# A change to a kernel

A Trainium2 kernel in raw Bass. Each change is traced through the code before it is run; then its result is given, and at the end why.

## The inputs

The reference program's inputs, by name, type and shape:

~~~text
x: float32 [128, 64, 128]
ctx_1024: float32 [128, 64, 128]
mask_BxS2_bf0: bool [128, 64]
L0_xattn_Wq: float32 [128, 1024]
L0_xattn_Wk: float32 [128, 1024]
L0_xattn_Wv: float32 [128, 1024]
L0_xattn_Wo: float32 [1024, 128]
L0_xattn_bo: float32 [128]
L0_ffn_ln_g: float32 [128]
L0_ffn_ln_b: float32 [128]
L0_ffn_rW: float32 [128, 8]
L0_ffn_rb: float32 [8]
L0_ffn_W1: float32 [8, 128, 256]
L0_ffn_b1: float32 [8, 256]
L0_ffn_W2: float32 [8, 256, 128]
L0_ffn_b2: float32 [8, 128]
~~~

## The kernel

This version passes the check below. Parts that the changes do not touch are left out, as marked.

~~~python
from contextlib import ExitStack
import concourse.bass as bass
from concourse import mybir
F32 = mybir.dt.float32
F32R = mybir.dt.float32r
BF16 = mybir.dt.bfloat16
U8 = mybir.dt.uint8
I32 = mybir.dt.int32
ALU = mybir.AluOpType
ACT = mybir.ActivationFunctionType
AX_X = mybir.AxisListType.X
P = 128
LN_EPS = 1e-5
NEG = -3.3895313892515355e38
TILE = 256
PAD_TOKEN = 20000.0
RING = 5
def pair_units(i):
    t, v, k, o = ([f"{u}{i}{a}" for a in range(n)] for u, n in (("T", 2), ("V", 2), ("K", 4), ("O", 2)))
    p = [f"P{i}"] if i % 2 == 0 else []
    routing = {2: ["RZ"], 3: ["RX"]}.get(i, [])
    return p + [v[0], k[0], t[0], k[1], t[1]] + routing + [k[2], k[3], v[1]] + o + (["RL"] if i == 2 else [])
ORDER = [name for i in range(4) for name in pair_units(i)]
ORDER_START = ["P2"] + [f"K{i}{a}" for i in (2, 3) for a in range(4)]
ORDER_FIRST = [name for name in ORDER if name[0] != "R" and name not in ("T00", "T01", "O00", "O01")]
ORDER_LAST = [name for name in ORDER if name not in ORDER_START]
ORDER_TAIL = ["T00", "T01", "O00", "O01", "RZ", "RL", "RX"]
assert len(ORDER) % RING == 0 and ORDER[-RING:] == ORDER_FIRST[-RING:]
def unit_owner(name):
    if name[0] == "P":
        return (2, 1)
    if name[0] in "KVO":
        return (1, 0)
    return {"T": (1, 0), "RZ": (1, 0), "RL": (0, 1), "RX": (0, 1)}[name if name[0] == "R" else "T"]
def total(order, who=None):
    return len(order) if who is None else sum(unit_owner(name)[who] for name in order)
class Group:
    def __init__(self, order, previous, base):
        self.order, self.previous, self.base = order, previous, base
        earlier = [] if previous is None else ORDER_START if order is ORDER_FIRST else ORDER_START + ORDER_FIRST
        self.phase = (len(earlier) + (len(ORDER_LAST) if order is ORDER_TAIL else 0)) % RING
    def count(self, who, n):
        return self.base(who) + total(self.order[:n], who)
    def done(self, name, who=None):
        return self.count(who, self.order.index(name) + 1)
    def freed(self, name):
        n = self.order.index(name) - RING
        if n < 0 and self.previous is None:
            return None
        before = self.order[n] if n >= 0 else self.previous[n]
        who = 1 if unit_owner(before)[1] else 0
        if n >= 0:
            return who, self.count(who, n + 1)
        return who, self.base(who) - (total(self.previous[n + 1:], who) if n < -1 else 0)
    def bank(self, name):
        return (self.phase + self.order.index(name)) % RING
def xattn_ffn_kernel(nc, x, ctx_in, mask, Wq, Wk, Wv, Wo, bo, ln_g, ln_b, rW, rb, W1, b1, W2, b2, out):
    B, S, D = x.shape
    INNER = Wq.shape[1]
    DH = 64
    H = INNER // DH
    E, _, HF = W1.shape
    FC = HF // P
    NP = B * S // P
    GP = 4
    NG = NP // GP
    TG = GP * P
    NTOK = B * S
    REGION = NTOK + TILE
    NB_MAX = NTOK // TILE
    NT = 2 * NTOK // TILE + E
    HS = S // 2
    assert S == 64 and D == P and H == 16 and E == 8 and FC == 2 and NG == 16 and NT % 8 == 0
    x_t = x.rearrange("(n two) s d -> (two s) n d", two=2)
    c_t = ctx_in.rearrange("(n two) s d -> (two s) n d", two=2)
    out_t = out.rearrange("(n two) s d -> (two s) n d", two=2)
    CONSTS = 8 + 2 * E + 3 + 4
    TAB_NEXT, TAB_ALL = 1, 19
    with ExitStack() as es:
        def sb(name, shape, dt=F32):
            return es.enter_context(nc.sbuf_tensor(name, shape, dt))
        def sem(name):
            return es.enter_context(nc.semaphore(name))
# ... lines 84 to 86 left out
        SUB = 2 * P
        zT = [sb(f"zT{i}", [P, SUB]) for i in range(2)]
        cTh = [sb(f"cTh{i}", [P, SUB], F32R) for i in range(2)]
        cTl = [sb(f"cTl{i}", [P, SUB], F32R) for i in range(2)]
        Ah = sb("Ah", [P, H, D], F32R)
        Al = sb("Al", [P, H, D], F32R)
# ... lines 93 to 160 left out
        def part(*shape):
            n = 1
            for d in shape:
                n *= d
            cols = flat[:, cursor[0]:cursor[0] + n]
            cursor[0] += n
            assert cursor[0] <= H * TG
            if len(shape) == 1:
                return cols
            names = "abc"[:len(shape)]
            return cols.rearrange(f"p ({' '.join(names)}) -> p {' '.join(names)}",
                                  **dict(zip(names[1:], shape[1:])))
        TJ = TILE // P
# ... lines 174 to 178 left out
        DEEP = 4
# ... lines 180 to 188 left out
        w_r = [Ah[:, 4 * i:4 * i + 4, :].rearrange("p h d -> p (h d)") for i in range(DEEP)]
        z_hi = [c[:, :] for c in (*cTh, *cTl)]
        z_lo = [Al[:, 2 * i:2 * i + 2, :].rearrange("p h d -> p (h d)") for i in range(DEEP)]
        w_b = [sb(f"w_b{i}", [3, D], BF16) for i in range(DEEP)]
# ... lines 193 to 198 left out
        mask_rows = nc.dram_tensor("mask_rows", [2, NP, S], U8, kind="Internal").ap()
        slots = nc.dram_tensor("slots", [REGION * E + TILE, D + 2], F32, kind="Internal").ap()
        mixed = nc.dram_tensor("mixed", [2 * B * S + DEEP * TILE, D], F32, kind="Internal").ap()
        bank = [es.enter_context(nc.psum_tensor(f"bank{i}", [P, 512], F32)) for i in range(8)]
# ... lines 203 to 213 left out
        unit = sem("unit")
        act_ev = sem("act_ev")
        dve_ev = sem("dve_ev")
        sc_ps = sem("sc_ps")
# ... lines 218 to 255 left out
        def aligned_loop(engine, first, end):
            return nc.Fori(first, end, engines=[engine], head_slot={engine: 0})
        ROUTE = 23
        def by_seq(par, b):
            return pr[par][:, :, :].rearrange("p (j b) s -> p j b s", b=2)[:, :, b, :]
        T_BANK = (0, 1, 2, 3)
        F_BANK = (4, 5, 6, 7)
        def quarter(k):
            return slice(4 * (k // 2 % 2), 4 * (k // 2 % 2) + 4)
        FIN = GP + 1
        def after_first(who):
            return total(ORDER_START, who) + total(ORDER_FIRST, who)
        start = Group(ORDER_START, None, lambda who: 0)
        tail = Group(ORDER_TAIL, ORDER_LAST,
                     lambda who: after_first(who) + total(ORDER, who) * (NG - 2) + total(ORDER_LAST, who))
        def group_of(g, first=False, last=False):
            if first:
                return Group(ORDER_FIRST, ORDER_START, lambda who: total(ORDER_START, who))
            return Group(ORDER_LAST if last else ORDER, ORDER,
                         lambda who: after_first(who) + total(ORDER, who) * (g - 1))
        @block.sync
# ... lines 277 to 293 left out
            def load_next(gr, g, last=False):
                sp.wait_ge(unit, gr.done("P0"))
                sp.dma_start(c_in[:, :, :], c_t[:, bass.ds(g * GP + GP, GP), :]).then_inc(ld_c, 16)
                if not last:
                    sp.wait_ge(st_ok, 9 * g + 18)
                    sp.dma_start(xs[:, bass.ds(g * GP + 2 * GP, GP), :],
                                 x_t[:, bass.ds(g * GP + 2 * GP, GP), :]).then_inc(ld_x, 16)
# ... lines 301 to 312 left out
            def load_tile(s, buf):
                row = sp.value_load(tile_row_i[0:1, bass.ds(s, 1)], min_val=0, max_val=REGION * E)
                sp.dma_start(zin[buf], slots[bass.ds(row, TILE), :].rearrange("(p j) c -> p j c", p=P)).then_inc(
                    zi[buf], 16)
# ... lines 317 to 326 left out
            def load_y(g, buf):
                sp.dma_start(y_in[buf], mixed[bass.ds(g * 2 * TG, 2 * TG), :].rearrange(
                    "(p k t) d -> p k t d", p=P, k=2)).then_inc(yl[buf], 16)
# ... lines 330 to 342 left out
        def _(pool):
# ... lines 344 to 371 left out
            def before_scatter(r, q=0):
                if not (isinstance(r, int) and r == 0):
                    pool.wait_ge(idle_ok, 2 * GP * (r - 1) + q + 1)
                pool.tensor_tensor(idle_p[:, q:q + 1], half[:, 0:1], half[:, 0:1], ALU.mult).then_inc(idle_ok, 1)
            def deviations(m, n, dev):
                wide = m["rs"].shape[1]
                pool.tensor_tensor(m["rs"][:, :], m["ve"][:, :], half[:, 0:wide], ALU.pow).then_inc(dev, 1)
            def centre(m, src, dst, mid):
                pool.tensor_tensor(dst, src, m["mv"][:, :, 0].unsqueeze(2).to_broadcast([P, GP, D]),
                                   ALU.subtract).then_inc(mid, 1)
            def scaled(rs, src, dst, done):
                pool.tensor_tensor(dst, src, rs.unsqueeze(2).to_broadcast([P, GP, D]), ALU.mult).then_inc(done, GP)
# ... lines 384 to 399 left out
            def x1_centre(r, first=False):
                if not first:
                    pool.wait_ge(base_ok, r)
                pool.wait_ge(s1_ok, 9 * r + 9)
                pool.wait_ge(s2_ok, r + 1)
                deviations(norm[1], r, r1_ok)
                centre(norm[1], xs[:, bass.ds(r * GP, GP), :], xp[:, :, :], xc_ok)
                pool.wait_ge(r1_ok, r + 1)
                pool.wait_ge(xc_ok, r + 1)
            def z2_rows(r, first=False):
                if not first:
                    pool.wait_ge(sent, 32 * GP * r)
                scaled(norm[1]["rs"][:, GP:2 * GP], xp[:, :, :], zrow[:, :, 0:D], zn_ok)
                pool.wait_ge(zn_ok, GP * r + GP)
            def x1_base(r):
                scaled(norm[1]["rs"][:, 0:GP], xp[:, :, :], xp[:, :, :], xp_ok)
                pool.wait_ge(xp_ok, GP * r + GP)
                if not (isinstance(r, int) and r in (0, NG - 1)):
                    pool.tensor_tensor(zrow[:, :, D], zrow[:, :, D], group_step[:, :], ALU.add).then_inc(tok_ok, 1)
                pool.tensor_tensor(xs[:, bass.ds(r * GP, GP), :], xs[:, bass.ds(r * GP, GP), :], xp[:, :, :],
                                   ALU.add).then_inc(base_ok, 1)
            def send_rows(rows, ix, first, end):
                for q in range(first, end):
                    k, t = q // GP, q % GP
                    pool.indirect_dma_start(
                        out=slots, out_offset=bass.IndirectOffsetOnAxis(ap=ix[:, k, t:t + 1], axis=0),
                        in_=rows[:, t, :], in_offset=None).then_inc(sent, 16)
            def send_at(r, gr, name, q):
                pool.wait_ge(unit, gr.done(name))
                before_scatter(r, q)
                send_rows(zrow, slot_ix, q, q + 1)
            def send(r, rows=zrow, ix=slot_ix, upto=2 * GP):
                pool.wait_ge(zn_ok, GP * r + GP)
                if not (isinstance(r, int) and r == 0):
                    pool.wait_ge(tok_ok, r)
                pool.wait_ge(ix_ok, r + 1)
                before_scatter(r)
                send_rows(rows, ix, 0, upto)
            def split_w1():
                pool.wait_ge(ld_e, 16 * (E + 1))
                pool.wait_ge(vec_ok, 1)
                high, low = experts[:, :, 0:HF], experts[:, :, HF:2 * HF]
                pool.tensor_scalar(low, high, gc, None, ALU.mult).then_inc(e1_ok, 1)
                pool.wait_ge(e1_ok, 1)
                pool.tensor_copy(high.bitcast(F32R), low).then_inc(e1_ok, 1)
                pool.wait_ge(e1_ok, 2)
                pool.tensor_tensor(low.bitcast(F32R), low, high, ALU.subtract).then_inc(e1_ok, 1)
# ... lines 447 to 454 left out
            send(0, upto=1)
            send_at(0, group_of(1), "O31", 1)
            send_at(0, group_of(2), "P0", 2)
            prep(3, group_of(2).done("P0"), between=lambda: send_at(0, group_of(2), "V00", 3),
# ... lines 459 to 465 left out
            with aligned_loop(mybir.EngineType.Pool, 3, NG - 1) as g:
                gr = group_of(g)
                send(g - 2, upto=1)
                send_at(g - 2, group_of(g - 1), "O31", 1)
                send_at(g - 2, gr, "P0", 2)
                prep(g + 1, gr.done("P0"), between=lambda: send_at(g - 2, gr, "V00", 3),
                     ahead=lambda: send_at(g - 2, gr, "T00", 4))
                send_at(g - 2, gr, "O00", 5)
                x1_centre(g - 1)
                send_at(g - 2, gr, "V10", 6)
                send_at(g - 2, gr, "T11", 7)
                z2_rows(g - 1)
                x1_base(g - 1)
            end = group_of(NG - 1, last=True)
            send(NG - 3, upto=1)
            send_at(NG - 3, group_of(NG - 2), "O31", 1)
            for q, name in enumerate(("P0", "V00", "T00", "O00")):
                send_at(NG - 3, end, name, q + 2)
            x1_centre(NG - 2)
            send_at(NG - 3, end, "V10", 6)
            send_at(NG - 3, end, "T11", 7)
            z2_rows(NG - 2)
            x1_base(NG - 2)
            send(NG - 2, upto=6)
            pool.wait_ge(unit, group_of(NG - 1, last=True).done("T31"))
            pool.iota(zlast[:, :, D], pattern=[[1, GP]], base=2 * TG * (NG - 1), channel_multiplier=2 * GP,
                      allow_small_or_imprecise_dtypes=True).then_inc(tok_ok, 1)
            x1_centre(NG - 1)
            send_rows(zrow, slot_ix, 6, 2 * GP)
            pool.wait_ge(zn_ok, GP * NG)
            x1_base(NG - 1)
            pool.wait_ge(att_ps, NP)
            pool.iota(tile_no, pattern=[[1, NT]], base=0, channel_multiplier=0,
                      allow_small_or_imprecise_dtypes=True).then_inc(tn_ok, 1)
            send(NG - 1, zlast, slot_ix_last)
            for s in range(NT):
                buf = s % DEEP
                pool.wait_ge(yi_ok, s + 1)
                pool.wait_ge(yv_ok, s + 1)
                for j in range(TJ):
                    pool.indirect_dma_start(
                        out=mixed, out_offset=bass.IndirectOffsetOnAxis(ap=ix_i[buf][:, j:j + 1], axis=0),
                        in_=y_sb[buf][:, j, :], in_offset=None).then_inc(out_s[buf], 16)
        @block.scalar
        def _(act):
            act.dma_start(mask_rows, mask.rearrange("(n two) s -> two n s", two=2)).then_inc(ld_m, 16)
            act.dma_start(vec_rows[0:E * FC, :], b1.rearrange("e (c p) -> (e c) p", p=P)).then_inc(ld_v, 16)
            act.dma_start(vec_rows[E * FC:E * FC + 1, :], ln_g.rearrange("(a d) -> a d", a=1)).then_inc(ld_v, 16)
            act.dma_start(vec_rows[E * FC + 1:E * FC + 2, :], ln_b.rearrange("(a d) -> a d", a=1)).then_inc(ld_v, 16)
            act.dma_start(bo_b[:, :], bo.rearrange("(a d) -> a d", a=1).to_broadcast([P, D])).then_inc(ld_v, 16)
            act.dma_start(rb_b[:, :], rb.rearrange("(a d) -> a d", a=1).to_broadcast([P, E])).then_inc(ld_v, 16)
            act.dma_start(rW_s[:, :], rW).then_inc(ld_v, 16)
            act.dma_start(experts[0:3, :, 2 * HF + B2:], b2.rearrange("(a e) d -> a e d", a=1).to_broadcast([3, E, D])).then_inc(ld_v, 16)
            act.wait_ge(ld_m, 16)
            for two in range(2):
                act.dma_start(mask_all[:, two, :, :], mask_rows[two:two + 1, :, :].to_broadcast([P, NP, S])).then_inc(
                    ld_m, 16)
            def input_unit(gr, name, par):
                act.wait_ge(unit, gr.done(name))
                ps = ring[gr.bank(name)]
                act.activation(zT[par][:, :], ps[:, 0:SUB], ACT.Copy).then_inc(act_ev, 1)
                act.activation(cTh[par][:, :], ps[:, SUB:2 * SUB], ACT.Copy).then_inc(act_ev, 1)
            def key_unit(gr, name):
                act.wait_ge(unit, gr.done(name))
                u = 4 * (int(name[1]) % 2) + int(name[2])
                par = 1 - int(name[1]) // 2
                act.activation(kfs[par][:, 2 * u:2 * u + 2, :],
                               ring[gr.bank(name)].rearrange("p (h t) -> p h t", h=2), ACT.Copy).then_inc(act_ev, 1)
            def turned(k):
                act.wait_ge(pro_t, k + 1)
                act.activation(wT[:, k // 2, 4 * (k % 2):4 * (k % 2) + 4, :],
                               bank[T_BANK[k]].rearrange("p (j n) -> p j n", n=P), ACT.Copy).then_inc(pro_ta, 1)
            Ap = Ah[:, :, :].rearrange("p (q two) d -> p two q d", two=2)
            def folded(k):
                act.wait_ge(pro_m, k + 1)
                src = bank[F_BANK[k]].rearrange("p (j n) -> p j n", n=D)
                act.activation(Ap[:, k % 2, quarter(k), :], src, ACT.Copy, scale=DH ** -0.5).then_inc(pro_h, 1)
            def split_v():
                act.wait_ge(ld_w[2], 16)
                act.activation(Vh[:, :, :], wv_s, ACT.Copy).then_inc(pro_h, 1)
            for k in range(3):
                turned(k)
            for k in range(4):
                folded(k)
            def r_unit(gr):
                act.wait_ge(unit, gr.done("RZ"))
                act.activation(z2T[:, :], ring[gr.bank("RZ")][:, :], ACT.Copy).then_inc(act_ev, 1)
            def r_exp(r):
                act.wait_ge(lg_ok, r + 1)
                act.activation(rt[:, 1], rt[:, 0], ACT.Exp).then_inc(ex_ok, 1)
            def t_unit(gr, name, n, t):
                act.wait_ge(unit, gr.done(name))
                act.activation(pT[:, 4 * t:4 * t + 4, :], ring[gr.bank(name)].rearrange("p (j q) -> p j q", q=P),
                               ACT.Copy).then_inc(act_ev, 1)
            def value_unit(gr, name, n, par):
                act.wait_ge(unit, gr.done(name))
                k = int(name[2])
                act.activation(vf[par][:, 8 * k:8 * k + 8, :],
                               ring[gr.bank(name)].rearrange("p (h d) -> p h d", d=DH), ACT.Copy).then_inc(act_ev, 1)
            def heads_unit(gr, name):
                act.wait_ge(unit, gr.done(name))
                b = int(name[2])
                src = ring[gr.bank(name)].rearrange("p (j x q) -> p j x q", x=2, q=HS)
                dst = oT[:, :, 64 * b:64 * b + 64].rearrange("p j (x q) -> p j x q", x=2)
                act.activation(dst, src[:, :, ::-1, :] if b else src, ACT.Copy).then_inc(act_ev, 1)
            def exp_half(n, par, t):
                act.wait_ge(shifted, 2 * n + t + 1)
                act.activation(by_seq(par, t), by_seq(par, t), ACT.Exp).then_inc(exped, 1)
            def seed(n, hf):
                rows = masks[hf][:, bass.ds(n, 1), :].to_broadcast([P, 8, S])
                act.activation(s_ps[hf][:, :].rearrange("p (h s) -> p h s", s=S), rows, ACT.Copy).then_inc(seeded, 1)
            def group(g, first=False, last=False):
                gr, r = group_of(g, first, last), g - 1
                for i in range(GP):
                    n, par = GP * g + i, i % 2
                    if i % 2 == 0 and not (last and i == 2):
                        input_unit(gr, f"P{i}", 1 - i // 2)
                    exp_half(n, par, 0)
                    value_unit(gr, f"V{i}0", n, par)
                    exp_half(n, par, 1)
                    keyed = not (last and i >= 2)
                    seeds = not (last and i == GP - 1)
                    if keyed:
                        key_unit(gr, f"K{i}0")
                    if not (first and i == 0):
                        t_unit(gr, f"T{i}0", n - 1, 0)
                    if keyed:
                        key_unit(gr, f"K{i}1")
                    if not (first and i == 0):
                        t_unit(gr, f"T{i}1", n - 1, 1)
                    if i == 2 and not first:
                        r_unit(gr)
                    if seeds:
                        if i == GP - 1:
                            act.wait_ge(mk_ok, 2 * g + 4)
                        elif first and i == 0:
                            act.wait_ge(mk_ok, 2)
                        seed(n + 1, 0)
                    if keyed:
                        key_unit(gr, f"K{i}2")
                    if seeds:
                        seed(n + 1, 1)
                    if keyed:
                        key_unit(gr, f"K{i}3")
                    value_unit(gr, f"V{i}1", n, par)
                    if not (first and i == 0):
                        for b in range(2):
                            heads_unit(gr, f"O{i}{b}")
                    if i == 3 and not first:
                        r_exp(r)
            input_unit(start, "P2", 0)
            for k in range(4):
                key_unit(start, f"K2{k}")
            split_v()
            for k in range(4):
                key_unit(start, f"K3{k}")
            group(0, first=True)
            group(1)
            with aligned_loop(mybir.EngineType.Activation, 2, NG - 1) as g:
                group(g)
            group(NG - 1, last=True)
            for t in range(2):
                t_unit(tail, f"T0{t}", NP - 1, t)
            for b in range(2):
                heads_unit(tail, f"O0{b}")
            r_unit(tail)
            r_exp(NG - 1)
            def hi_part(s, deep):
                act.wait_ge(ct_ps, s + 1)
                if not isinstance(s, int) or s >= DEEP:
                    act.wait_ge(up_ps, s - DEEP + 1)
                act.activation(z_hi[deep], bank[deep % 2][:, 0:TILE], ACT.Copy).then_inc(ch_hi, 1)
            def hidden(s, deep):
                act.wait_ge(up_ps, s + 1)
                if not isinstance(s, int) or s >= DEEP:
                    act.wait_ge(dn_ps, s - DEEP + 1)
                for c in range(FC):
                    act.activation(hid[deep][:, c, :], bank[2 + deep % 2][:, c * TILE:(c + 1) * TILE], ACT.Gelu,
                                   bias=w_f[deep][:, B1 + c:B1 + c + 1]).then_inc(gl_ok, 1)
            def results(s, deep):
                act.wait_ge(dn_ps, s + 1)
                if not isinstance(s, int) or s >= DEEP:
                    act.wait_ge(out_s[deep], 4 * TJ * (s - deep))
                act.activation(y_sb[deep], bank[4 + deep % 2][:, 0:TJ * D].rearrange("p (j d) -> p j d", d=D),
                               ACT.Copy).then_inc(yv_ok, 1)
            for s in range(2 * DEEP):
                hi_part(s, s % DEEP)
# ... lines 653 to 665 left out
            def scale_second(g, buf):
                act.wait_ge(yl[buf], 4 * (g - buf) + 16)
                for t in range(GP):
                    act.activation(y_in[buf][:, 1, t, :], y_in[buf][:, 1, t, :], ACT.Copy,
                                   scale=wgt[:, 1, bass.ds(g * GP + t, 1)]).then_inc(ysc, 1)
            act.wait_ge(rt_ok, ROUTE * NG)
# ... lines 672 to 675 left out
        def _(pe):
            def split_product(ps, lh, ll, rh, rl, ahead=None):
                pe.matmul(ps, lh, rh, start=True, stop=False)
                pe.matmul(ps, lh, rl, start=False, stop=False)
                if ahead is not None:
                    ahead()
                return pe.matmul(ps, ll, rh, start=False, stop=True)
            def turn(k):
                w = (wq_s, wk_s)[k // 2]
                pe.wait_ge(ld_w[k // 2], 16)
                for j in range(4):
                    last = pe.transpose(bank[T_BANK[k]][:, j * P:(j + 1) * P], w[:, k % 2, j * P:(j + 1) * P],
                                        ident[:, :])
                last.then_inc(pro_t, 1)
            def fold(k):
                for q in range(4):
                    for half in range(2):
                        j = quarter(k).start + q
                        rows = slice(64 * half, 64 * half + 64)
                        last = pe.matmul(bank[F_BANK[k + half]][:, q * D:(q + 1) * D], wT[rows, 1, j, :],
                                         wT[rows, 0, j, :], start=True, stop=True)
                        if q == 3:
                            last.then_inc(pro_m, 1)
            def warm(times):
                for _ in range(times):
                    pe.matmul(bank[7][:, :], warm_b[:, 0:P], warm_b[:, :], start=True, stop=True)
# ... lines 702 to 711 left out
            def ring_free(gr, name):
                before = gr.freed(name)
                if before is not None:
                    pe.wait_ge(dve_ev if before[0] else act_ev, before[1])
            def input_unit(gr, name, g, half):
                ring_free(gr, name)
                ps = ring[gr.bank(name)]
                pe.wait_ge(z_ok, GP * g + GP)
                for t in range(2):
                    pe.transpose(ps[:, t * P:(t + 1) * P], z[:, 2 * half + t, :], ident[:, :])
                pe.wait_ge(ld_c, 16 * g + 16)
                for t in range(2):
                    last = pe.transpose(ps[:, SUB + t * P:SUB + (t + 1) * P], c_in[:, 2 * half + t, :], ident[:, :])
                last.then_inc(unit, 1)
            def r_transposes(gr, r, rows=zrow):
                ring_free(gr, "RZ")
                ps = ring[gr.bank("RZ")]
                pe.wait_ge(zn_ok, GP * r + GP)
                for t in range(GP):
                    last = pe.transpose(ps[:, t * P:(t + 1) * P], rows[:, t, 0:D], ident[:, :])
                last.then_inc(unit, 1)
            def r_logits(gr):
                ring_free(gr, "RL")
                ps = ring[gr.bank("RL")]
                pe.wait_ge(act_ev, gr.done("RZ", 0))
                for t in range(GP):
                    last = pe.matmul(ps[:, t * E:(t + 1) * E], z2T[:, t * P:(t + 1) * P], rW_g[:, :],
                                     start=True, stop=True)
                last.then_inc(unit, 1)
            def r_ranks(gr, r):
                ring_free(gr, "RX")
                ps = ring[gr.bank("RX")]
                pe.wait_ge(ch_ok, r + 1)
                pe.matmul(ps[:, 0:GP * E].rearrange("p (t e) -> p t e", e=E), upper_b[:, :], chosen_b[:, :, :],
                          start=True, stop=False, skip_group_check=True)
                for t in range(GP - 1):
                    later = GP - 1 - t
                    pe.matmul(ps[:, (t + 1) * E:GP * E].rearrange("p (t e) -> p t e", e=E), ones_b[:, :],
                              chosen_b[:, t, :].unsqueeze(1).to_broadcast([P, later, E]),
                              start=False, stop=(t == GP - 2), skip_group_check=True)
                for t in range(GP):
                    last = pe.matmul(ps[:, GP * E:GP * E + E], ones_b[:, :], chosen_b[:, t, :],
                                     start=(t == 0), stop=(t == GP - 1), skip_group_check=True)
                last.then_inc(unit, 1)
            def t_half(gr, name, n, par, t):
                ring_free(gr, name)
                ps = ring[gr.bank(name)]
                pe.wait_ge(probs, 2 * n + 2)
                for q in range(4):
                    j = 4 * t + q
                    last = pe.transpose(ps[:, q * P:(q + 1) * P],
                                        pr[par][:, 2 * j:2 * j + 2, :].rearrange("p a s -> p (a s)"), ident[:, :])
                last.then_inc(unit, 1)
            def heads_free(gr, i):
                pe.wait_ge(act_ev, gr.done(f"T{i}1", 0))
                for b in range(2):
                    ring_free(gr, f"O{i}{b}")
            def attend(gr, i, par):
                into = [ring[gr.bank(f"O{i}{b}")] for b in range(2)]
                for j in range(H // 2):
                    for h2 in range(2):
                        for b in range(2):
                            seq, place = slice(64 * b, 64 * b + 64), slice(64 * h2, 64 * h2 + 64)
                            last = pe.matmul(into[b][place, S * j:S * j + S], vf[par][seq, 2 * j + h2, :],
                                             pT[seq, j, place], start=True, stop=True, skip_group_check=True)
                            if j == H // 2 - 1 and h2 == 1:
                                last.then_inc(unit, 1)
            def project(n, taken):
                pe.wait_ge(act_ev, taken)
                if not (isinstance(n, int) and n == 0):
                    pe.wait_ge(att_ok, n)
                for j in range(H // 2):
                    last = pe.matmul(o_ps[:, 0:D], oT[:, j, :], wo_s[:, j, :], start=(j == 0), stop=(j == H // 2 - 1))
                last.then_inc(att_ps, 1)
            def scores(n, i):
                par, at = i // 2, P * (i % 2)
                banks = [s_ps[b][:, :].rearrange("p (j s) -> p j s", s=S) for b in range(2)]
                if isinstance(n, int) and n == 0:
                    for b in range(2):
                        pe.matmul(banks[b], ident_b[:, :], masks[b][:, n, :].unsqueeze(1).to_broadcast([P, 8, S]),
                                  start=True, stop=False, skip_group_check=True)
                else:
                    pe.wait_ge(seeded, 2 * n)
                keys = kfs[par].rearrange("p (j two) t -> p two j t", two=2)
                def block_product(b, h2, late_q, late_k):
                    place, q, k = 64 * h2 + HS * (late_q ^ b), at + 64 * b + HS * late_q, at + 64 * b + HS * late_k
                    return pe.matmul(banks[b][place:place + HS, :, HS * late_k:HS * late_k + HS],
                                     zT[par][:, q:q + HS], keys[:, h2, :, k:k + HS],
                                     start=False, stop=True, skip_group_check=True)
                for b in range(2):
                    for h2 in range(2):
                        for late_q in range(2):
                            block_product(b, h2, late_q, 0)
                for h2 in range(2):
                    for b in range(2):
                        last = block_product(b, h2, 1, 1)
                        if h2 == 1:
                            last.then_inc(sc_ps, 1)
            def value_unit(gr, name, i, ahead=None):
                ring_free(gr, name)
                k, par = int(name[2]), i // 2
                toks = slice(P * (i % 2), P * (i % 2) + P)
                split_product(ring[gr.bank(name)][:, :], cTh[par][:, toks], cTl[par][:, toks], Vh[:, k, :],
                              Vl[:, k, :], ahead).then_inc(unit, 1)
            def key_unit(gr, name):
                ring_free(gr, name)
                u, par = 4 * (int(name[1]) % 2) + int(name[2]), 1 - int(name[1]) // 2
                for a in range(2):
                    last = split_product(ring[gr.bank(name)][:, SUB * a:SUB * (a + 1)], Ah[:, 2 * u + a, :],
                                         Al[:, 2 * u + a, :], cTh[par][:, :], cTl[par][:, :])
                last.then_inc(unit, 1)
            def group(g, first=False, last=False):
                gr, r = group_of(g, first, last), g - 1
                kept = start if first else group_of(0, True) if isinstance(g, int) and g == 1 else group_of(g - 1)
                for i in range(GP):
                    n, par = GP * g + i, i % 2
                    if f"P{i}" in gr.order:
                        input_unit(gr, f"P{i}", g + i // 2, 1 - i // 2)
                    if first and i == 0:
                        pe.wait_ge(fold_ok, 1)
                    if i % 2 == 0:
                        keys = kept if i == 0 else gr
                        if i == 0:
                            if first:
                                pe.wait_ge(consts, CONSTS)
                                pe.wait_ge(mk_ok, 2)
                        pe.wait_ge(act_ev, keys.done("K33" if i == 0 else "K13", 0))
                    scores(n, i)
                    keyed = not (last and i >= 2)
                    if first and i == 0:
                        pe.wait_ge(pro_l, 5)
                    value_unit(gr, f"V{i}0", i)
                    if keyed:
                        if i % 2 == 0:
                            pe.wait_ge(dve_ev, gr.done(f"P{i}", 1))
                        key_unit(gr, f"K{i}0")
                    if not (first and i < 2):
                        project(n - 2, gr.done(f"O{i - 1}1", 0) if i else kept.done("O31", 0))
                    if not (first and i == 0):
                        t_half(gr, f"T{i}0", n - 1, 1 - par, 0)
                    if keyed:
                        key_unit(gr, f"K{i}1")
                    if not (first and i == 0):
                        t_half(gr, f"T{i}1", n - 1, 1 - par, 1)
                    if i == 2 and not first:
                        r_transposes(gr, r)
                    if i == 3 and not first:
                        r_ranks(gr, r)
                    if keyed:
                        key_unit(gr, f"K{i}2")
                        key_unit(gr, f"K{i}3")
                    attends = not (first and i == 0)
                    value_unit(gr, f"V{i}1", i, (lambda: heads_free(gr, i)) if attends else None)
                    if attends:
                        attend(gr, i, 1 - par)
                    if i == 2 and not first:
                        r_logits(gr)
            input_unit(start, "P2", 0, 0)
            pe.wait_ge(ld_v, 16 * 7)
            pe.wait_ge(pro_l, 4)
            pe.transpose(bank[7][:, 0:E * FC + 2], vec_rows[:, :],
                         ident[0:E * FC + 2, 0:E * FC + 2]).then_inc(vec_ps, 1)
            pe.wait_ge(act_ev, start.done("P2", 0))
            pe.wait_ge(dve_ev, start.done("P2", 1))
            for k in range(4):
                key_unit(start, f"K2{k}")
            for k in range(4):
                key_unit(start, f"K3{k}")
            pe.wait_ge(vec_ok, 2)
            pe.wait_ge(ld_w[3], 16)
            pe.matmul(bank[7][:, 0:E], bc_wide[:, :], rW_s[:, :], start=True, stop=True).then_inc(fold_ps, 1)
            group(0, first=True)
            group(1)
            with aligned_loop(mybir.EngineType.PE, 2, NG - 1) as g:
                group(g)
            group(NG - 1, last=True)
            project(NP - 2, group_of(NG - 1, last=True).done("O31", 0))
            for t in range(2):
                t_half(tail, f"T0{t}", NP - 1, 1, t)
            heads_free(tail, 0)
            attend(tail, 0, 1)
            project(NP - 1, tail.done("O01", 0))
            r_transposes(tail, NG - 1, zlast)
            r_logits(tail)
            r_ranks(tail, NG - 1)
            pe.wait_ge(ld_b, 16)
            for u in range(E * FC):
                last = pe.matmul(bank[6][:, u:u + 1], w1_raw[:, u // FC, (u % FC) * P:(u % FC + 1) * P], bc,
                                 start=True, stop=True)
            last.then_inc(fold_ps, 1)
            def rows_t(s, deep):
                pe.wait_ge(zi[deep], 4 * (s - deep) + 16)
                if not isinstance(s, int) or s >= 2:
                    pe.wait_ge(cl_lo, s - 1)
                for j in range(TJ):
                    last = pe.transpose(bank[deep % 2][:, j * P:(j + 1) * P], zin[deep][:, j, 0:D], ident[:, :])
                last.then_inc(ct_ps, 1)
            def up(s, deep):
                pe.wait_ge(cl_lo, s + 1)
                pe.wait_ge(wc_ok, 3 * s + 3)
                if not isinstance(s, int) or s >= 2:
                    pe.wait_ge(gl_ok, FC * (s - 1))
                for c in range(FC):
                    last = split_product(bank[2 + deep % 2][:, c * TILE:(c + 1) * TILE],
                                         w_r[deep][:, c * P:(c + 1) * P], w_r[deep][:, HF + c * P:HF + (c + 1) * P],
                                         z_hi[deep], z_lo[deep])
                last.then_inc(up_ps, 1)
            def down(s, deep):
                pe.wait_ge(gl_ok, FC * (s + 1))
                if not isinstance(s, int) or s >= 2:
                    pe.wait_ge(yv_ok, s - 1)
                for j in range(TJ):
                    for c in range(FC):
                        pe.matmul(bank[4 + deep % 2][:, j * D:(j + 1) * D],
                                  hid[deep][:, c, j * P:(j + 1) * P], w_f[deep][:, c * D:(c + 1) * D],
                                  start=(c == 0), stop=False)
                    last = pe.matmul(bank[4 + deep % 2][:, j * D:(j + 1) * D], ones_b[0:3, :], w_b[deep][:, :],
                                     start=False, stop=True)
                last.then_inc(dn_ps, 1)
# ... lines 931 to 945 left out
        @block.vector
        def _(dve):
            def norm_stats(src, m, done, g):
                for t in range(GP):
                    dve.bn_stats(m["st"][:, t, :], src(t)).then_inc(done, 1)
                dve.wait_ge(done, 9 * g + 4)
                dve.memset(idle[:, :], 0.0)
                for t in range(GP):
                    dve.bn_aggr(m["mv"][:, t, :], m["st"][:, t, :]).then_inc(done, 1)
                dve.wait_ge(done, 9 * g + 8)
                dve.tensor_scalar(m["ve"][:, 0:GP], m["mv"][:, :, 1], LN_EPS, None, ALU.add).then_inc(done, 1)
            def twice_normed(r):
                dve.tensor_scalar(norm[1]["ve"][:, GP:2 * GP], norm[1]["mv"][:, :, 1], 1.0 + LN_EPS, LN_EPS * LN_EPS,
                                  ALU.mult, ALU.add).then_inc(s2_ok, 1)
            def prep_stats(g):
                dve.wait_ge(ld_x, 16 * g + 16)
                norm_stats(lambda t: xs[:, g * GP + t, :], norm[0], st_ok, g)
            def turned(k):
                dve.wait_ge(pro_t, k + 1)
                dve.tensor_copy(wT[:, k // 2, 4 * (k % 2):4 * (k % 2) + 4, :],
                                bank[T_BANK[k]].rearrange("p (j n) -> p j n", n=P)).then_inc(pro_td, 1)
            def split_b2(k):
                b2 = experts[0:3, :, 2 * HF + B2:]
                if k == 0:
                    dve.tensor_scalar(not_first[:, :], upper_b[0:3, 1:3], 1.0, None, ALU.subtract).then_inc(b2_ok, 1)
                elif k % 2 == 1:
                    dve.wait_ge(b2_ok, k)
                    dve.tensor_copy(b2_parts[:, :, :], b2).then_inc(b2_ok, 1)
                else:
                    dve.wait_ge(b2_ok, k)
                    dve.scalar_tensor_tensor(out=b2, in0=b2_parts[:, :, :], scalar=not_first[:, k // 2 - 1:k // 2],
                                             in1=b2, op0=ALU.mult, op1=ALU.add).then_inc(b2_ok, 1)
            Ahp = Ah[:, :, :].rearrange("p (q two) d -> p two q d", two=2)
            Alp = Al[:, :, :].rearrange("p (q two) d -> p two q d", two=2)
            def folded(k):
                dve.wait_ge(pro_h, k + 1)
                src = bank[F_BANK[k]].rearrange("p (j n) -> p j n", n=D)
                js = quarter(k)
                dve.scalar_tensor_tensor(out=Alp[:, k % 2, js, :], in0=src, scalar=DH ** -0.5,
                                         in1=Ahp[:, k % 2, js, :].bitcast(F32), op0=ALU.mult,
                                         op1=ALU.subtract).then_inc(pro_l, 1)
            dve.memset(warm_b[:, :], 0.5).then_inc(warm_ok, 1)
            turned(3)
            prep_stats(0)
            for k in range(4):
                folded(k)
            def mask_tables(g):
                pairs = bass.ds(g * GP, GP)
                for b, rows in enumerate((causal_q, causal_t)):
                    dve.scalar_tensor_tensor(out=masks[b][:, pairs, :], in0=mask_all[:, b, pairs, :], scalar=NEG,
                                             in1=rows[:, :].unsqueeze(1).to_broadcast([P, GP, S]), op0=ALU.mult,
                                             op1=ALU.min).then_inc(mk_ok, 1)
            def input_unit(gr, name, par):
                dve.wait_ge(act_ev, gr.done(name, 0))
                dve.tensor_tensor(cTl[par][:, :], ring[gr.bank(name)][:, SUB:2 * SUB], cTh[par][:, :].bitcast(F32),
                                  ALU.subtract).then_inc(dve_ev, 1)
            def add_attention(n):
                dve.wait_ge(att_ps, n + 1)
                dve.tensor_tensor(xs[:, n, :], o_ps[:, 0:D], xs[:, n, :], ALU.add).then_inc(att_ok, 1)
            def shift_half(n, par, t):
                hs = slice(8 * t, 8 * t + 8)
                src = s_ps[t][:, :].rearrange("p (h s) -> p h s", s=S)
                dve.wait_ge(sc_ps, 2 * n + t + 1)
                dve.reduce_max(mx[:, par, hs], src, AX_X).then_inc(sm_st, 1)
                dve.wait_ge(sm_st, 6 * n + t + 1)
                dve.tensor_tensor(by_seq(par, t), src, mx[:, par, hs].unsqueeze(2).to_broadcast([P, 8, S]),
                                  ALU.subtract).then_inc(shifted, 1)
            def normalize_half(n, par, t):
                hs = slice(8 * t, 8 * t + 8)
                dve.wait_ge(exped, 2 * n + t + 1)
                dve.reduce_sum(sm[:, par, hs], by_seq(par, t), AX_X).then_inc(sm_st, 1)
                dve.wait_ge(sm_st, 6 * n + 2 * t + 3)
                dve.reciprocal(ri[:, par, hs], sm[:, par, hs]).then_inc(sm_st, 1)
                dve.wait_ge(sm_st, 6 * n + 2 * t + 4)
                dve.tensor_tensor(by_seq(par, t), by_seq(par, t),
                                  ri[:, par, hs].unsqueeze(2).to_broadcast([P, 8, S]), ALU.mult).then_inc(probs, 1)
            wide_ranks = rank[:, :].unsqueeze(1).to_broadcast([P, GP, E])
            def wide(a):
                return a.unsqueeze(2).to_broadcast([P, GP, E])
            class Chain:
                def __init__(self, r, at):
                    self.r, self.at = r, at
                def step(self, ins):
                    self.at += 1
                    ins.then_inc(rt_ok, 1)
                    dve.wait_ge(rt_ok, ROUTE * self.r + self.at)
            def route_a(gr, r, rows=zrow, first=False):
                ch = Chain(r, 0)
                ps = ring[gr.bank("RL")]
                dve.wait_ge(unit, gr.done("RL"))
                dve.tensor_tensor(rt[:, 2], ps[:, 0:GP * E].rearrange("p (t e) -> p t e", e=E),
                                  rb_sum[:, :].unsqueeze(1).to_broadcast([P, GP, E]), ALU.add).then_inc(dve_ev, 1)
                dve.wait_ge(dve_ev, gr.done("RL", 1))
                ch.step(dve.reduce_max(rq[:, 0], rt[:, 2], AX_X))
                dve.tensor_tensor(rt[:, 0], rt[:, 2], wide(rq[:, 0]), ALU.subtract).then_inc(lg_ok, 1)
                dve.wait_ge(lg_ok, r + 1)
                ch.step(dve.scalar_tensor_tensor(out=rt[:, 3], in0=rt[:, 0], scalar=0.0, in1=wide_ranks,
                                                 op0=ALU.is_equal, op1=ALU.mult))
                if not first:
                    dve.wait_ge(sent, 32 * GP * r)
                ch.step(dve.reduce_max(rows[:, :, D + 1], rt[:, 3], AX_X))
                ch.step(dve.tensor_tensor(rt[:, 4], wide_ranks, wide(rows[:, :, D + 1]), ALU.is_equal))
                ch.step(dve.scalar_tensor_tensor(out=rt[:, 5], in0=rt[:, 4], scalar=-1e30, in1=rt[:, 0],
                                                 op0=ALU.mult, op1=ALU.add))
                ch.step(dve.reduce_max(rq[:, 2], rt[:, 5], AX_X))
                ch.step(dve.tensor_tensor(rt[:, 6], rt[:, 5], wide(rq[:, 2]), ALU.is_equal))
                ch.step(dve.tensor_tensor(rt[:, 6], rt[:, 6], wide_ranks, ALU.mult))
# ... lines 1053 to 1056 left out
            def route_b(r):
# ... lines 1058 to 1067 left out
                for k in range(2):
                    dve.tensor_tensor(rt[:, 8 if k else 6], rt[:, 7], rt[:, 4 + k], ALU.mult).then_inc(rt_ok, 1)
                ch.at += 2
                dve.wait_ge(rt_ok, ROUTE * r + ch.at)
                for k in range(2):
                    ins = dve.reduce_sum(wgt[:, k, bass.ds(r * GP, GP)], rt[:, 8 if k else 6], AX_X)
                    ins.then_inc(rt_ok, 1)
                ch.at += 2
                assert ch.at == ROUTE
            def route_c(gr, r, ix=slot_ix):
                ch = Chain(r, 10)
                ps = ring[gr.bank("RX")]
                dve.wait_ge(unit, gr.done("RX"))
                ch.step(dve.tensor_tensor(rt[:, 2], ps[:, 0:GP * E].rearrange("p (t e) -> p t e", e=E),
                                          next_slot[:, :].unsqueeze(1).to_broadcast([P, GP, E]), ALU.add))
                dve.tensor_tensor(next_slot[:, :], ps[:, GP * E:GP * E + E], next_slot[:, :],
                                  ALU.add).then_inc(dve_ev, 1)
                for k in range(2):
# ... lines 1086 to 1093 left out
            def group(g, first=False, last=False):
                gr, r = group_of(g, first, last), g - 1
                second = isinstance(g, int) and g == 1
                kept = group_of(0, True) if second else group_of(g - 1)
                for i in range(GP):
                    n, par = GP * g + i, i % 2
# ... lines 1100 to 1109 left out
                    if not (first and i < 2):
                        dve.wait_ge(unit, (gr if i else kept).done(f"T{i - 1 if i else 3}1"))
                    shift_half(n, par, 0)
                    shift_half(n, par, 1)
# ... lines 1114 to 1174 left out
            def step(ins):
                count[0] += 1
                ins.then_inc(tab, 1)
                dve.wait_ge(tab, count[0])
# ... lines 1179 to 1213 left out
            def weights(s, deep):
                e = dve.value_load(tile_e_i[0:1, bass.ds(s, 1)], min_val=0, max_val=E - 1)
                src = experts[:, bass.ds(e, 1), :].rearrange("p a c -> p (a c)")
                if not isinstance(s, int) or s >= DEEP:
                    dve.wait_ge(dn_ps, s - DEEP + 1)
                dve.tensor_copy(w_r[deep], src[:, 0:2 * HF]).then_inc(wc_ok, 1)
                dve.tensor_copy(w_f[deep], src[:, 2 * HF:2 * HF + B2]).then_inc(wc_ok, 1)
                dve.tensor_copy(w_b[deep][:, :], b2_parts[:, bass.ds(e, 1), :].rearrange("p a d -> p (a d)")).then_inc(
                    wc_ok, 1)
            def lo_part(s, deep):
                dve.wait_ge(ch_hi, s + 1)
                if not isinstance(s, int) or s >= DEEP:
                    dve.wait_ge(up_ps, s - DEEP + 1)
                dve.tensor_tensor(z_lo[deep], bank[deep % 2][:, 0:TILE], z_hi[deep].bitcast(F32),
                                  ALU.subtract).then_inc(cl_lo, 1)
            def destinations(s, deep):
                dve.wait_ge(zi[deep], 4 * (s - deep) + 16)
                dve.tensor_scalar(ix_f[deep][:, 0, :], zin[deep][:, :, D + 1], tile_code[:, bass.ds(s, 1)],
                                  float(-GP), ALU.is_equal, ALU.mult).then_inc(yi_st, 1)
                dve.wait_ge(yi_st, 2 * s + 1)
                dve.scalar_tensor_tensor(out=ix_f[deep][:, 1, :], in0=ix_f[deep][:, 0, :], scalar=float(GP),
                                         in1=zin[deep][:, :, D], op0=ALU.add, op1=ALU.add).then_inc(yi_st, 1)
            def places(s, deep):
                dve.wait_ge(yi_st, 2 * s + 2)
                if not isinstance(s, int) or s >= DEEP:
                    dve.wait_ge(out_s[deep], 4 * TJ * (s - deep))
                dve.tensor_tensor(ix_i[deep][:, :], ix_f[deep][:, 1, :], pad_ix[:, deep, :], ALU.min).then_inc(yi_ok, 1)
            def tile_in(s, deep):
                weights(s, deep)
                destinations(s, deep)
                lo_part(s, deep)
# ... lines 1245 to 1254 left out
            def add_experts(g, buf):
                dve.wait_ge(yl[buf], 4 * (g - buf) + 16)
                for t in range(GP):
                    dve.scalar_tensor_tensor(
                        out=xs[:, g * GP + t, :], in0=y_in[buf][:, 0, t, :],
                        scalar=wgt[:, 0, bass.ds(g * GP + t, 1)], in1=xs[:, g * GP + t, :],
                        op0=ALU.mult, op1=ALU.add).then_inc(fin, 1)
                dve.wait_ge(ysc, GP * g + GP)
                dve.wait_ge(fin, FIN * g + GP)
                base = xs[:, bass.ds(g * GP, GP), :]
                dve.tensor_tensor(base, y_in[buf][:, 1], base, ALU.add).then_inc(fin, 1)
# ... lines 1266 to 1269 left out
_INS = ['x', 'ctx_1024', 'mask_BxS2_bf0', 'L0_xattn_Wq', 'L0_xattn_Wk', 'L0_xattn_Wv', 'L0_xattn_Wo', 'L0_xattn_bo',
        'L0_ffn_ln_g', 'L0_ffn_ln_b', 'L0_ffn_rW', 'L0_ffn_rb', 'L0_ffn_W1', 'L0_ffn_b1', 'L0_ffn_W2', 'L0_ffn_b2']
_OUTS = [((128, 64, 128), 'float32')]
def kernel(**inputs):
# ... lines 1274 to 1279 left out
    for name in _INS:
        a = _np.ascontiguousarray(inputs[name])
        arrays[f"in_{name}_dram"] = a
        args.append(nc.dram_tensor(f"in_{name}_dram", a.shape, _mybir.dt.from_np(a.dtype), kind="ExternalInput").ap())
    for i, (shape, dtype) in enumerate(_OUTS):
        dt = _mybir.dt.from_np(_np.dtype(dtype))
        args.append(nc.dram_tensor(f"out_{i}_dram", shape, dt, kind="ExternalOutput").ap())
    xattn_ffn_kernel(nc, *args)
    r = _run(nc, [arrays], core_ids=[0])
    got = tuple(r.results[0][f"out_{i}_dram"] for i in range(len(_OUTS)))
    return got[0]
~~~

## The check

Each version is built for the chip and then run in the instruction-level simulator with its race detector on. The run must end, and the outputs must be finite and agree with the reference within bounds. A version can fail by a data race, a semaphore race, a deadlock, NaN or inf, wrong values, a read of memory that it has not written, or a refusal by the build. The simulator fills memory that was never written with NaN and refuses most reads of bytes that still belong to an earlier tile.

## Change 1, to the kernel above

~~~diff
--- before.py
+++ after.py
@@ -19,7 +19,7 @@
     t, v, k, o = ([f"{u}{i}{a}" for a in range(n)] for u, n in (("T", 2), ("V", 2), ("K", 4), ("O", 2)))
     p = [f"P{i}"] if i % 2 == 0 else []
     routing = {2: ["RZ"], 3: ["RX"]}.get(i, [])
-    return p + [v[0], k[0], t[0], k[1], t[1]] + routing + [k[2], k[3], v[1]] + o + (["RL"] if i == 2 else [])
+    return p + [v[0], k[0], k[1], t[0], t[1]] + routing + [k[2], k[3], v[1]] + o + (["RL"] if i == 2 else [])
 ORDER = [name for i in range(4) for name in pair_units(i)]
 ORDER_START = ["P2"] + [f"K{i}{a}" for i in (2, 3) for a in range(4)]
 ORDER_FIRST = [name for name in ORDER if name[0] != "R" and name not in ("T00", "T01", "O00", "O01")]
@@ -523,8 +523,8 @@
             def input_unit(gr, name, par):
                 act.wait_ge(unit, gr.done(name))
                 ps = ring[gr.bank(name)]
+                act.activation(cTh[par][:, :], ps[:, SUB:2 * SUB], ACT.Copy).then_inc(act_ev, 1)
                 act.activation(zT[par][:, :], ps[:, 0:SUB], ACT.Copy).then_inc(act_ev, 1)
-                act.activation(cTh[par][:, :], ps[:, SUB:2 * SUB], ACT.Copy).then_inc(act_ev, 1)
             def key_unit(gr, name):
                 act.wait_ge(unit, gr.done(name))
                 u = 4 * (int(name[1]) % 2) + int(name[2])
@@ -587,11 +587,10 @@
                     seeds = not (last and i == GP - 1)
                     if keyed:
                         key_unit(gr, f"K{i}0")
-                    if not (first and i == 0):
-                        t_unit(gr, f"T{i}0", n - 1, 0)
                     if keyed:
                         key_unit(gr, f"K{i}1")
                     if not (first and i == 0):
+                        t_unit(gr, f"T{i}0", n - 1, 0)
                         t_unit(gr, f"T{i}1", n - 1, 1)
                     if i == 2 and not first:
                         r_unit(gr)
@@ -841,17 +840,16 @@
                     if first and i == 0:
                         pe.wait_ge(pro_l, 5)
                     value_unit(gr, f"V{i}0", i)
+                    if not (first and i < 2):
+                        project(n - 2, gr.done(f"O{i - 1}1", 0) if i else kept.done("O31", 0))
                     if keyed:
                         if i % 2 == 0:
                             pe.wait_ge(dve_ev, gr.done(f"P{i}", 1))
                         key_unit(gr, f"K{i}0")
-                    if not (first and i < 2):
-                        project(n - 2, gr.done(f"O{i - 1}1", 0) if i else kept.done("O31", 0))
-                    if not (first and i == 0):
-                        t_half(gr, f"T{i}0", n - 1, 1 - par, 0)
                     if keyed:
                         key_unit(gr, f"K{i}1")
                     if not (first and i == 0):
+                        t_half(gr, f"T{i}0", n - 1, 1 - par, 0)
                         t_half(gr, f"T{i}1", n - 1, 1 - par, 1)
                     if i == 2 and not first:
                         r_transposes(gr, r)
@@ -996,7 +994,7 @@
                                              in1=rows[:, :].unsqueeze(1).to_broadcast([P, GP, S]), op0=ALU.mult,
                                              op1=ALU.min).then_inc(mk_ok, 1)
             def input_unit(gr, name, par):
-                dve.wait_ge(act_ev, gr.done(name, 0))
+                dve.wait_ge(act_ev, gr.done(name, 0) - 1)
                 dve.tensor_tensor(cTl[par][:, :], ring[gr.bank(name)][:, SUB:2 * SUB], cTh[par][:, :].bitcast(F32),
                                   ALU.subtract).then_inc(dve_ev, 1)
             def add_attention(n):
~~~

### Trace

1. Hunks in order.
- `pair_units`: `t[0]` and `k[1]` swap, giving P, V0, K0, K1, T0, T1. This touches ring banks and the counts on `unit` and `act_ev`.
- ACT `input_unit`: `cTh` is now copied before `zT`. Both read one ring bank and each increments `act_ev`.
- ACT `group`: T0 is evacuated after K1, into `pT`.
- PE `group`: `project` moves ahead of K0 and T0 moves after K1. This touches `o_ps`, `oT` and the ring.
- DVE `input_unit`: its wait drops by one, to `gr.done(name, 0) - 1`. It then reads the ring bank and `cTh`, and writes `cTl`.

2. Do the three orders agree? For pair 0 of a middle group, ORDER reads P0, V00, K00, K01, T00, T01. PE issues P0, V00, (project), K00, K01, T00, T01, and ACT evacuates in that same order. In the first group T00 and T01 drop out, leaving P0, V00, K00, K01, K02, K03. In the last group the `keyed` guards drop K2x and K3x, matching ORDER_LAST. The length and the last five names (K32, K33, V31, O30, O31) do not change, so the assert holds.

3. Can the earlier `project` block for ever? At i=0 it waits for `kept.done("O31", 0)`, an ACT evacuation of the previous group; at later i, for O of pair i-1. `heads_unit` precedes this pair's ACT work, and its producer `attend` was issued earlier on PE. `att_ok >= n` covers additions of pairs whose projections were issued earlier. Part of DVE `group` is left out, so its exact placement cannot be read. No printed wait of the moved call needs this pair's K0.

4. Does T0 after K1 disturb `pT`? `attend` still follows T1, and `heads_free` still waits for `act_ev` at T1, which on ACT follows T0 and K1. That closes it.

5. What does the reduced DVE wait prove? `unit_owner("P0")` is (2, 1): two ACT increments and one DVE. The first increment now belongs to `act.activation(cTh[par][:, :], ps[:, SUB:2 * SUB], ACT.Copy)`. The wait one short is therefore met when `cTh` is written, so the data read as `cTh[par]` is ready. ACT is the only producer of `act_ev` and is strict FIFO, so the value is not ambiguous.

6. What does the wait no longer prove? The second copy, `act.activation(zT[par][:, :], ps[:, 0:SUB], ACT.Copy)`, may still be reading. DVE then reads columns 256 to 511 of that ring bank while ACT reads columns 0 to 255 of it. All 512 fp32 columns are one 2 KiB bank, on all partitions. The Trainium skill's PSUM page says that ScalarE and VectorE may not access one bank and quadrant together, reads against reads and disjoint columns included. No printed line orders these two. That is an unordered bank conflict for each P unit.

7. Does the bank's reuse still see both readers finished? `freed` picks `who = 1 if unit_owner(before)[1] else 0`; for P this is DVE alone. The old DVE wait implied both ACT reads; the new one implies only `cTh`. In group 0, ORDER_FIRST has P0 at index 0 and K03 at index 5, in the same bank. K03's `ring_free` waits only for `dve_ev` at P0, then PE overwrites columns 0 to 511, including those that the `zT` copy reads.

8. Could another PE wait cover that `zT` read? Before K03, PE waits for `act_ev` at `start.done("K33", 0)`, earlier than P0's increments. V00, K00, K01 and K02 free K30, K31, K32 and K33 of ORDER_START, also earlier. K00 waits for `dve_ev` at P0, which has the same gap. So nothing printed orders the `zT` read before K03's write.

9. A middle trip: P0 is followed five units later by T01. V00, K00, K01 and T00 free K33, V31, O30 and O31 of the previous group. `project` waits for O31, and `probs` at pair n-1 depends on ACT work before P0. T01 too is gated only by DVE. In practice ACT will usually have finished, but that is timing, not a semaphore.

10. The start unit: K30 reuses P2's bank, but PE has `pe.wait_ge(act_ev, start.done("P2", 0))`, so the reuse is ordered there. The DVE/ACT overlap of step 6 is present even here. The `zT` readers in `scores` wait for K33 or K13 on `act_ev`, past the copy.

11. The faults are the concurrent DVE and ACT access of one bank, and the PE overwrite unordered with the `zT` read. Both come from the shortened wait; the first arises already at P2. The forecast is a data race, with the write-after-read at K03 supporting it even if read against read were not reported.

Verdict before the run: it fails with a data race (chance of passing: 6 in 100).

### Result

The version failed with a data race.

~~~text
PsumBankConflict: PSUM bank conflict (core 0): DVE READ(bank0) and the earlier Activation READ(bank0) both use PSUM bank 0, partitions 0-31, and nothing orders them: the earlier instruction is Activation instruction #19 and engine DVE is only synchronized with Activation instructions through #18.
Prior Instruction I-1608 : ACT Activation out=[dt.float32@zT0_set:[[256, 128], [1, 256]]] in=[dt.float32@bank0_set:[[512, 128], [1, 256]], 0, 1, 0] func=ActivationFunctionType.Copy  update:S[act_ev]++1
Current Instruction I-4896 : DVE TensorTensor wait:S[act_ev]>=1 out=[dt.float32r@cTl0_set:[[256, 128], [1, 256]]] in=[dt.float32@bank0_set+256:[[512, 128], [1, 256]], dt.float32@cTh0_set:[[256, 128], [1, 256]]] op=AluOpType.subtract  update:S[dve_ev]++1
~~~

## Trying a fix

Step 6 found this, and step 10 placed it at P2: `act_ev` 1 covers Activation #18, the `cTh` copy, while #19, the `zT0` copy, still reads bank0 beside the DVE subtract. The repair must wait for 2; one shared line also closes steps 7 to 9.

~~~diff
--- before.py
+++ after.py
@@ -995,5 +995,5 @@
                                              op1=ALU.min).then_inc(mk_ok, 1)
             def input_unit(gr, name, par):
-                dve.wait_ge(act_ev, gr.done(name, 0) - 1)
+                dve.wait_ge(act_ev, gr.done(name, 0))
                 dve.tensor_tensor(cTl[par][:, :], ring[gr.bank(name)][:, SUB:2 * SUB], cTh[par][:, :].bitcast(F32),
                                   ALU.subtract).then_inc(dve_ev, 1)
~~~

With the full count, DVE touches the bank only after both ACT copies, and `dve_ev` again implies both, so K03 and T01 overwrite a bank that is fully read. The copy order, the K1/T0 swap and the earlier `project` stay. The remaining risk is a wait in the left-out part of DVE `group` that clashes with the earlier `project`; the printed waits show no cycle, so a pass is likely. Chance of passing: 89 in 100.

The patched version passed the check.

The pass confirms that waiting for both ACT copies removes the reported conflict and that the reordering kept runs clean. The K03 and T01 overwrites were never reported, so that they were open in the failing version rests on the counts; the patched version was not run on a chip. The patch cures the fault and gives up the DVE start after `cTh` alone; the swapped copies stay but no longer release DVE early. The forecast's risk in DVE `group` was a guess at left-out lines.

## Why change 1 failed

The deciding rule is on the PSUM page of the Trainium skill: ScalarE and VectorE may not access one bank and quadrant at the same time, reads and disjoint columns included. Before the change, the full wait, `gr.done(name, 0)`, kept DVE off the bank until both ACT copies had finished. On a chip, overlapping reads would raise `PSUM_COLLISION`, and the page reports wrong data for colliding readers.

The trace in hindsight. Step 6 decided it, on the counts of step 5, and step 10 placed it at the start unit. The extension in step 6 to "each P unit" rests on left-out lines, since the DVE calls of `input_unit` are not printed; the result shows one pair of instructions only. The overwrite of steps 7 to 9 was not reported, but its counts recompute: `K03` is index 5 in `ORDER_FIRST` and frees `P0`, and `V00`, `K00`, `K01`, `K02` free `K30` to `K33`. The pass of the patched version settles, for the simulator, the doubt of step 3 about the left-out part of DVE `group`, as that version keeps the reordering.

To carry over. When a wait is lowered to release a consumer after the first of two evacuations of one PSUM bank, check that the other engine's remaining access to that bank, in the same quadrants, is still ordered against the consumer, even at disjoint columns. Check too whether the bank's reuse relied on that wait.
